# A change to a kernel

A Trainium2 kernel in Tile for eight cores. Each change is traced through the code before it is run; then its result is given, and at the end why.

## The inputs

From the reference program:

~~~python
kernel_name = 'mk_prb_d1_jaxref_r4_7df91a'
_drawn_inputs = setup_float32
def setup_float32(seed: int=0):
    np.random.seed(seed)
    _w = jnp.asarray
    def _L0_attn_setup():
        import math
        import jax, jax.numpy as jnp
        import numpy as np
        IN_F, OUT_F, HID = (1024, 1024, 1024)
        WINDOW, STRIPES = (6, 3)
        def make_sparse_mask(n_in=IN_F, n_out=OUT_F, window=WINDOW, stripes=STRIPES):
            m = np.zeros((n_in, n_out), dtype=np.float32)
            stride = int(math.sqrt(n_in))
            for k in range(stripes):
                ps = stride * k
                for i in range(0, n_in, window):
                    m[ps + i:ps + i + window, i:i + window] = 1.0
            mb = m.astype(bool)
            return jnp.asarray((mb | mb.T).astype(np.float32))
        key = jax.random.key(0)
        k1, k2, k3, k4 = jax.random.split(key, 4)
        scale = 1.0 / math.sqrt(IN_F)
        x = jax.random.normal(k1, (8, 192, IN_F), dtype=jnp.float32)
        w1 = jax.random.normal(k2, (HID, IN_F), dtype=jnp.float32) * scale
        w2 = jax.random.normal(k3, (OUT_F, HID), dtype=jnp.float32) * scale
        b2 = jax.random.normal(k4, (OUT_F,), dtype=jnp.float32) * scale
        return {'x': x, 'w1': w1, 'w2': w2, 'b2': b2, 'sparse_mask': make_sparse_mask()}
    _L0_attn_in = _L0_attn_setup()
    def _L0_ffn_setup():
        import jax, jax.numpy as jnp
        import numpy as np
        E4M3_MAX = 448.0
        E5M2_MAX = 57344.0
        EPS = 1e-12
        IN_FEATURES = 1024
        OUT_FEATURES = 1024
        BATCH, SEQ = (1, 512)
        def _amax_to_scale(amax, fp8_max):
            return fp8_max / jnp.maximum(amax, EPS)
        def _to_fp8_saturated(t, fp8_max, fp8_dtype):
            return jnp.clip(t, -fp8_max, fp8_max).astype(fp8_dtype)
        key = jax.random.key(0)
        kx, kw, kb = jax.random.split(key, 3)
        x = jax.random.normal(kx, (BATCH, SEQ, IN_FEATURES), dtype=jnp.float32)
        weight = jax.random.normal(kw, (OUT_FEATURES, IN_FEATURES), dtype=jnp.float32) * 0.02
        bias = jax.random.normal(kb, (OUT_FEATURES,), dtype=jnp.float32) * 0.02
        return {'x': x, 'weight': weight, 'bias': bias}
    _L0_ffn_in = _L0_ffn_setup()
    _d = {'L0_attn_x': _L0_attn_in['x'], 'L0_attn_w1': _L0_attn_in['w1'], 'L0_attn_w2': _L0_attn_in['w2'], 'L0_attn_b2': _L0_attn_in['b2'], 'L0_attn_sparse_mask': _L0_attn_in['sparse_mask'], 'L0_ffn_weight': _L0_ffn_in['weight'], 'L0_ffn_bias': _L0_ffn_in['bias']}
    _x0 = _d['L0_attn_x']
    _d['L0_attn_x'] = jax.random.normal(jax.random.fold_in(jax.random.key(0), 1), (8, 512, 1024), dtype=_x0.dtype)
    del _x0
    return _d
def setup_float32(seed=0):
    import zlib
    import numpy as np
    out = dict(_drawn_inputs(seed))
    spreads = {}
    factors = {'L0_attn_b2': 4.58, 'L0_ffn_bias': 3.428}
    for name, (base, spread) in spreads.items():
        noise = np.random.default_rng([zlib.crc32(name.encode()), seed]).standard_normal(out[name].shape)
        drawn = base * np.exp(spread * noise) if base else spread * noise
        out[name] = jnp.asarray(drawn.astype(out[name].dtype))
    for name, factor in factors.items():
        out[name] = (out[name] * factor).astype(out[name].dtype)
    return out
def setup_inputs():
    return {k: jnp.asarray(v).astype(jnp.bfloat16) for k, v in setup_float32(0).items()}
~~~

## The kernel

This version passes the check below.

~~~python
from concourse import bass, mybir
from concourse.libnrt import PhysicalAddress, get_dma_mask_from_physical, logical_to_physical_core_id
from concourse.masks import make_identity
F32 = mybir.dt.float32
BF = mybir.dt.bfloat16
ALU = mybir.AluOpType
ACT = mybir.ActivationFunctionType
AX = mybir.AxisListType
CORES = ("core_a", "core_b", "hbm")
C_X = float(2**21 + 1)
C_W = float(2**20 + 1)
def input_shard_spec():
    return {
        "L0_attn_x": (CORES, None, None),
        "L0_attn_w1": (None, "core_a"),
        "L0_attn_sparse_mask": ("core_a", None),
    }
def kernel(tc, ins, outs):
    nc = tc.nc
    x_d, w1_d, w2_d = ins["L0_attn_x"], ins["L0_attn_w1"], ins["L0_attn_w2"]
    b2_d, mask_d = ins["L0_attn_b2"], ins["L0_attn_sparse_mask"]
    fw_d, fb_d = ins["L0_ffn_weight"], ins["L0_ffn_bias"]
    out_d = outs[0]
    pieces = [(0, 0, 512), (0, 512, 512), (1, 0, 512), (1, 512, 512), (2, 0, 512), (2, 512, 512), (3, 0, 512),
              (3, 512, 256), (3, 768, 256)]
    with (
        tc.sbuf_pool(name="const", bufs=1) as cp,
        tc.sbuf_pool(name="work", bufs=2) as wp,
        tc.psum_pool(name="ptp", bufs=2) as ptp,
        tc.psum_pool(name="pacc", bufs=6) as pacc,
        tc.manual_schedule(),
    ):
        fw = cp.tile([128, 1024], BF, name="fw")
        x = [cp.tile([128, 1024], BF, name=f"x{i}") for i in range(4)]
        w2 = cp.tile([128, 2, 1024], BF, name="w2")
        w1 = [cp.tile([128, 2, 512], BF, name=f"w1_{k}") for k in range(4)]
        mask = cp.tile([128, 4, 2, 128], BF, name="mask")
        fbB = cp.tile([128, 1024], BF, name="fbB")
        b2B = cp.tile([128, 1024], BF, name="b2B")
        CI = [(c, m) for c in range(2) for m in range(2)]
        attn_mine = {cm: cp.tile([128, 2, 128], BF, name=f"attn_mine{cm[0]}{cm[1]}") for cm in CI}
        attn_all = {cm: cp.tile([128, 8, 2, 128], BF, name=f"attn_all{cm[0]}{cm[1]}") for cm in CI}
        fwT = cp.tile([128, 2, 8, 64], BF, name="fwT")
        wqT_mine = [cp.tile([128, 8, 64], BF, name=f"wqT_mine{c}") for c in range(2)]
        wqT_all = {cm: cp.tile([128, 8, 4, 64], BF, name=f"wqT_all{cm[0]}{cm[1]}") for cm in CI}
        wm_mine = cp.tile([128, 1], F32, name="wm_mine")
        wm_all = cp.tile([128, 8, 1], F32, name="wm_all")
        xm_mine = cp.tile([128, 1], F32, name="xm_mine")
        xm_all = cp.tile([128, 8, 1], F32, name="xm_all")
        o = [cp.tile([128, n], BF, name=f"o{j}") for j, (_, _, n) in enumerate(pieces)]
        o_all = [cp.tile([128, 7, n], BF, name=f"o_all{j}") for j, (_, _, n) in enumerate(pieces)]
        w1v = w1_d[:, :].rearrange("(k p) s -> p k s", p=128)
        maskv = mask_d[:, :].rearrange("(i p) t -> p i t", p=128)
        def load_x(eng, i):
            eng.dma_start(out=x[i][:], in_=x_d[0, i * 128 : (i + 1) * 128, :])
        def load_w1(eng, k):
            eng.dma_start(out=w1[k][:], in_=w1v[:, 2 * k : 2 * k + 2, :])
        def load_w2(c):
            nc.sync.dma_start(out=w2[:, c, :], in_=w2_d[bass.ds(quarter * 128 + c * 512, 128), :])
        def load_mask(c):
            nc.sync.dma_start(out=mask[:, :, c, :], in_=maskv[:, :, bass.ds(quarter * 128 + c * 512, 128)])
        load_x(nc.sync, 0)
        load_x(nc.scalar, 1)
        load_w1(nc.scalar, 0)
        pid = nc.sync.partition_id()
        quarter = pid % 4
        load_w2(0)
        load_w1(nc.sync, 1)
        load_w1(nc.scalar, 2)
        load_w1(nc.sync, 3)
        load_mask(0)
        for c in range(2):
            nc.sync.dma_start(out=fw[c * 64 : (c + 1) * 64, :], in_=fw_d[bass.ds(pid * 64 + c * 512, 64), :])
        load_w2(1)
        load_x(nc.sync, 2)
        load_mask(1)
        load_x(nc.sync, 3)
        warm = cp.tile([128, 512], BF, name="warm")
        nc.vector.memset(warm[:], 0.0)
        dummy = cp.tile([128, 8], BF, name="dummy")
        nc.scalar.activation(out=dummy[:], in_=warm[:, 0:8], func=ACT.Gelu)
        ident = cp.tile([128, 128], F32, name="ident")
        identb = cp.tile([128, 128], BF, name="identb")
        make_identity(nc, ident[:])
        nc.vector.tensor_copy(out=identb[:], in_=ident[:])
        ones = cp.tile([1, 128], F32, name="ones")
        nc.vector.memset(ones[:], 1.0)
        onesb = cp.tile([1, 128], BF, name="onesb")
        nc.vector.memset(onesb[:], 1.0)
        eps = cp.tile([128, 1], F32, name="eps")
        nc.vector.memset(eps[:], 1e-5)
        mhalf = cp.tile([128, 4], F32, name="mhalf")
        nc.vector.memset(mhalf[:], -0.5)
        def pe_warm(count):
            p = pacc.tile([128, 512], F32, name="acc")
            for _ in range(count):
                nc.tensor.matmul(p[:], warm[:, 0:128], warm[:], start=True, stop=True)
        stats = cp.tile([128, 4, 2, 6], F32, name="stats")
        mv = [cp.tile([128, 2], F32, name=f"mv{i}") for i in range(4)]
        rstd_t = cp.tile([128, 4], F32, name="rstd_t")
        nm_t = cp.tile([128, 4], F32, name="nm_t")
        rstd = [rstd_t[:, i : i + 1] for i in range(4)]
        nm = [nm_t[:, i : i + 1] for i in range(4)]
        nmr_t = cp.tile([128, 4], F32, name="nmr_t")
        nmr = [nmr_t[:, i : i + 1] for i in range(4)]
        ss_t = cp.tile([128, 4], F32, name="ss_t")
        xhi = cp.tile([128, 4], F32, name="xhi")
        xlo = cp.tile([128, 4], F32, name="xlo")
        g = [cp.tile([128, 2, 512], BF, name=f"g{i}") for i in range(4)]
        xnT = [cp.tile([128, 8, 128], BF, name=f"xnT{i}") for i in range(4)]
        xqT = [cp.tile([128, 8, 128], BF, name=f"xqT{i}") for i in range(4)]
        def partition_max(col, dst):
            p = pacc.tile([128, 512], F32, name="acc")
            nc.tensor.matmul(p[:, 0:128], col.to_broadcast([128, 128]), ident[:], start=True, stop=True)
            nc.vector.tensor_reduce(out=dst, in_=p[:, 0:128], axis=AX.X, op=ALU.max)
        def global_scale(all_, limit, name):
            m = cp.tile([128, 1], F32, name=name + "_m")
            nc.vector.tensor_reduce(out=m[:], in_=all_[:, :, 0], axis=AX.X, op=ALU.max)
            sc = cp.tile([128, 2], F32, name=name + "_s")
            nc.vector.tensor_scalar(out=sc[:, 1:2], in0=m[:], scalar1=1e-12, scalar2=1.0 / limit,
                                    op0=ALU.max, op1=ALU.mult)
            nc.vector.reciprocal(out=sc[:, 0:1], in_=sc[:, 1:2])
            return sc
        def rstd_ops(i):
            nc.gpsimd.tensor_tensor(out=rstd[i], in0=rstd[i], in1=mhalf[:, 0:1], op=ALU.pow)
            nc.gpsimd.tensor_tensor(out=nmr[i], in0=nm[i], in1=rstd[i], op=ALU.mult)
        def bn_half(i, h):
            nc.vector.bn_stats(out=stats[:, i, h, :], in_=x[i][:, h * 512 : (h + 1) * 512])
        def bn(i):
            bn_half(i, 0)
            bn_half(i, 1)
            bn_end(i)
        def bn_end(i):
            nc.vector.bn_aggr(out=mv[i][:], in_=stats[:, i, :, :])
            nc.vector.tensor_scalar(out=rstd[i], in0=mv[i][:, 1:2], scalar1=eps[:], scalar2=None, op0=ALU.add)
            nc.vector.tensor_scalar(out=nm[i], in0=mv[i][:, 0:1], scalar1=-1.0, scalar2=None, op0=ALU.mult)
            rstd_ops(i)
        def act_mean(i):
            nc.scalar.activation(out=fbB[:], in_=x[i][:], func=ACT.Identity, scale=-1.0 / 1024.0, accum_out=nm[i])
        def dve_mean(i):
            nc.vector.tensor_scalar(out=b2B[:], in0=x[i][:], scalar1=-1.0 / 1024.0, scalar2=None, op0=ALU.mult, op1=ALU.add,
                                    accum_out=nm[i])
        def act_square(i):
            nc.scalar.activation(out=fbB[:], in_=x[i][:], func=ACT.Square, bias=nm[i], accum_out=ss_t[:, i : i + 1])
        def act_stats_end(lo, hi):
            nc.gpsimd.tensor_scalar(out=rstd_t[:, lo:hi], in0=ss_t[:, lo:hi], scalar1=1.0 / 1024.0, scalar2=eps[:],
                                    op0=ALU.mult, op1=ALU.add)
            nc.gpsimd.tensor_tensor(out=rstd_t[:, lo:hi], in0=rstd_t[:, lo:hi], in1=mhalf[:, lo:hi], op=ALU.pow)
            nc.gpsimd.tensor_tensor(out=nmr_t[:, lo:hi], in0=nm_t[:, lo:hi], in1=rstd_t[:, lo:hi], op=ALU.mult)
        def extremes(i, junk):
            for dst, op in ((xhi, ALU.max), (xlo, ALU.min)):
                nc.vector.tensor_scalar(out=junk, in0=x[i][:], scalar1=nm[i], scalar2=None, op0=ALU.add, op1=op,
                                        accum_out=dst[:, i : i + 1])
        def row_amax():
            xcol = cp.tile([128, 1], F32, name="xcol")
            nc.vector.scalar_tensor_tensor(out=xhi[:], in0=xlo[:], scalar=-1.0, in1=xhi[:], op0=ALU.mult, op1=ALU.max)
            nc.vector.tensor_tensor_reduce(out=xlo[:], in0=xhi[:], in1=rstd_t[:], scale=1.0, scalar=0.0, op0=ALU.mult,
                                           op1=ALU.max, accum_out=xcol[:])
            return xcol
        xn = {}
        def normalize(i):
            xn[i] = wp.tile([128, 1024], BF, name="xn", bufs=2)
            nc.gpsimd.tensor_scalar(out=xn[i][:], in0=x[i][:], scalar1=rstd[i], scalar2=nmr[i],
                                    op0=ALU.mult, op1=ALU.add)
        def normalize_act(i):
            xn[i] = wp.tile([128, 1024], BF, name="xn", bufs=2)
            nc.scalar.activation(out=xn[i][:], in_=x[i][:], func=ACT.Identity, scale=rstd[i], bias=nmr[i])
        def transposes(src):
            p = ptp.tile([128, 8, 128], BF, name="tp")
            for k in range(8):
                nc.tensor.transpose(p[:, k, :], src[:, k * 128 : (k + 1) * 128], identb[:])
            return p
        def transpose8(src, dst):
            p = transposes(src)
            nc.scalar.copy(out=dst, in_=p[:])
        with tc.collective(
            replica_groups=[list(range(8))],
            shared_outs=[t[:] for t in [*attn_all.values(), *wqT_all.values(), wm_all, xm_all, *o_all]],
            sems=10 + len(pieces),
        ) as cc:
            s_wm, s_xm = cc.sems[:2]
            s_attn = dict(zip(CI, cc.sems[2:6]))
            s_wq = dict(zip(CI, cc.sems[6:10]))
            s_o = cc.sems[10:]
            def bcast(dst, src, sem):
                inc = cc.remote_dma_broadcast_einops(dst, src, remote_sem=sem, repeat="R p f -> S p R f")
                cc.wait_inc(sem, inc, acquire=[dst])
            pe_warm(12)
            bn(0)
            normalize(0)
            extremes(0, b2B[:])
            w2T = cp.tile([128, 2, 8, 128], BF, name="w2T")
            p = transposes(w2[:, 0, :])
            for h in range(2):
                nc.scalar.copy(out=w2T[:, 0, 4 * h : 4 * h + 4, :], in_=p[:, 4 * h : 4 * h + 4, :])
            pe_warm(5)
            bn(1)
            normalize(1)
            extremes(1, b2B[:])
            pa = {cm: pacc.tile([128, 512], F32, name="acc") for cm in CI}
            KS = [0, 1, 4, 5, 2, 3, 6, 7]
            def attn_mm(c, ks):
                def mm(i, k):
                    nc.tensor.matmul(pa[c, i // 2][:, i % 2 * 128 : i % 2 * 128 + 128],
                                     w1[k // 2][:, k % 2, i * 128 : (i + 1) * 128],
                                     w2T[:, c, k, :], start=(k == KS[0] and i % 2 == 0), stop=(k == KS[-1] and i % 2 == 1))
                for k in ks:
                    for i in range(4):
                        mm(i, k)
            def attn_mask(c, m):
                nc.vector.tensor_tensor(out=attn_mine[c, m][:], in0=pa[c, m][:, 0:256].rearrange("p (h t) -> p h t", h=2),
                                        in1=mask[:, 2 * m : 2 * m + 2, c, :], op=ALU.mult)
            def attn_send(c, m):
                bcast(attn_all[c, m][:].rearrange("p r h t -> p r (h t)"),
                      attn_mine[c, m][:].rearrange("p h t -> p (h t)"), s_attn[c, m])
            xb = [cp.tile([128, 2, 512], F32, name=f"xb{i}") for i in range(4)]
            def bias(i, c):
                cs = slice(c * 512, (c + 1) * 512)
                nc.gpsimd.tensor_tensor(out=xb[i][:, c, :], in0=x[i][:, cs], in1=fbB[:, cs], op=ALU.add)
            def y_start(i, c):
                return pacc.tile([128, 512], F32, name="acc")
            def y_part(p, i, c, lo, hi):
                for e in range(lo, hi):
                    m, a, h = e // 4, e // 2 % 2, e % 2
                    nc.tensor.matmul(p[:], xnT[i][:, 4 * a + 2 * m + h, :], attn_all[c, m][:, a * 4 : a * 4 + 4, h, :],
                                     start=(e == 0), stop=(e == 7))
            def y_piece(p, i, c, m):
                y_part(p, i, c, 4 * m, 4 * m + 4)
            def y_end(p, i, c):
                nc.vector.tensor_tensor(out=p[:], in0=p[:], in1=b2B[:, c * 512 : (c + 1) * 512], op=ALU.add)
                nc.scalar.activation(out=g[i][:, c, :], in_=p[:], func=ACT.Gelu)
            def y(i, c):
                p = y_start(i, c)
                for m in range(2):
                    y_piece(p, i, c, m)
                y_end(p, i, c)
            attn_mm(0, KS)
            for m in range(2):
                attn_mask(0, m)
                attn_send(0, m)
            transpose8(xn[0], xnT[0][:])
            wcol = cp.tile([128, 1], F32, name="wcol")
            nc.vector.tensor_reduce(out=wcol[:], in_=fw[:], axis=AX.X, op=ALU.max, apply_absolute_value=True)
            p = transposes(w2[:, 1, :])
            nc.vector.tensor_copy(out=w2T[:, 1, :, :], in_=p[:])
            p = transposes(fw)
            nc.scalar.copy(out=fwT[:].rearrange("p c k n -> p k c n"), in_=p[:].rearrange("p k (c n) -> p k c n", c=2))
            dve_mean(2)
            transpose8(xn[1], xnT[1][:])
            act_square(2)
            partition_max(wcol[:], wm_mine[:])
            bcast(wm_all[:], wm_mine[:], s_wm)
            attn_mm(1, KS)
            dve_mean(3)
            act_square(3)
            extremes(2, b2B[:])
            extremes(3, g[3][:].rearrange("p c n -> p (c n)"))
            for row, dst in ((fb_d, fbB), (b2_d, b2B)):
                nc.sync.dma_start(out=dst[:], in_=row[:].rearrange("(o t) -> o t", o=1).to_broadcast([128, 1024]))
            act_stats_end(2, 4)
            normalize(3)
            normalize_act(2)
            py = [y_start(i, 0) for i in range(2)]
            y_piece(py[0], 0, 0, 0)
            xcol = row_amax()
            y_piece(py[1], 1, 0, 0)
            y_part(py[0], 0, 0, 4, 6)
            ws = global_scale(wm_all, 448.0, "ws")
            wsc = cp.tile([128, 1], F32, name="wsc")
            nc.vector.tensor_scalar(out=wsc[:], in0=ws[:, 0:1], scalar1=C_W, scalar2=None, op0=ALU.mult)
            partition_max(xcol[:], xm_mine[:])
            bcast(xm_all[:], xm_mine[:], s_xm)
            for m in range(2):
                attn_mask(1, m)
                attn_send(1, m)
            fwTf = fwT[:].rearrange("p c k n -> p (c k n)")
            wt = wp.tile([128, 1024], F32, name="v", bufs=3)
            nc.scalar.activation(out=wt[:], in_=fwTf, func=ACT.Abs, scale=wsc[:])
            wv = wp.tile([128, 1024], F32, name="v", bufs=3)
            nc.vector.tensor_scalar(out=wv[:], in0=fwTf, scalar1=ws[:, 0:1], scalar2=None, op0=ALU.mult)
            wd = wp.tile([128, 1024], F32, name="d", bufs=1)
            def quant_w(c):
                cs = slice(c * 512, (c + 1) * 512)
                nc.vector.scalar_tensor_tensor(out=wd[:, cs], in0=wt[:, cs], scalar=C_W * 2.0**-6, in1=wv[:, cs],
                                               op0=ALU.max, op1=ALU.subtract)
                nc.vector.scalar_tensor_tensor(out=wqT_mine[c][:].rearrange("p k n -> p (k n)"), in0=wt[:, cs],
                                               scalar=C_W * 2.0**-6, in1=wd[:, cs], op0=ALU.max, op1=ALU.subtract)
            def send_w(c, m):
                bcast(wqT_all[c, m][:].rearrange("p r k n -> p r (k n)"),
                      wqT_mine[c][:, 4 * m : 4 * m + 4, :].rearrange("p k n -> p (k n)"), s_wq[c, m])
            y_part(py[0], 0, 0, 6, 8)
            transpose8(xn[2], xnT[2][:])
            quant_w(0)
            for m in range(2):
                send_w(0, m)
            y_piece(py[1], 1, 0, 1)
            transpose8(xn[3], xnT[3][:])
            quant_w(1)
            for m in range(2):
                send_w(1, m)
            xs = global_scale(xm_all, 57344.0, "xs")
            v_, q_ = {}, {}
            def quant_v(i):
                v_[i] = wp.tile([128, 1024], F32, name="v", bufs=3)
                src = xnT[i][:].rearrange("p k n -> p (k n)")
                if i == 0:
                    nc.vector.tensor_scalar(out=v_[i][:], in0=src, scalar1=xs[:, 0:1], scalar2=None, op0=ALU.mult)
                else:
                    nc.scalar.activation(out=v_[i][:], in_=src, func=ACT.Copy, scale=xs[:, 0:1])
            quant_v(0)
            p20 = y_start(2, 0)
            y_part(p20, 2, 0, 0, 8)
            for c in range(2):
                for i in range(4):
                    bias(i, c)
            inv = cp.tile([128, 1], F32, name="inv")
            d_ = {}
            def quant_d(i):
                d_[i] = wp.tile([128, 1024], F32, name="d", bufs=1)
                nc.vector.scalar_tensor_tensor(out=d_[i][:], in0=v_[i][:], scalar=C_X, in1=v_[i][:], op0=ALU.mult,
                                               op1=ALU.subtract)
            def quant_q(i, halves=1):
                q = xqT[i][:].rearrange("p k n -> p (k n)")
                n = 1024 // halves
                for h in range(halves):
                    hs = slice(h * n, (h + 1) * n)
                    nc.vector.scalar_tensor_tensor(out=q[:, hs], in0=v_[i][:, hs], scalar=C_X, in1=d_[i][:, hs],
                                                   op0=ALU.mult, op1=ALU.subtract)
            def quant(i, halves=1):
                quant_d(i)
                quant_q(i, halves)
            def residual(i, c):
                nc.vector.tensor_tensor(out=xb[i][:, c, :], in0=g[i][:, c, :], in1=xb[i][:, c, :], op=ALU.add)
            def ffn_piece(p, j, m):
                i, n0, n = pieces[j]
                c, r0, rn = n0 // 512, n0 % 512 // 64, n // 64
                for k in range(4):
                    nc.tensor.matmul(p[:, 0:n], xqT[i][:, 4 * m + k, :], wqT_all[c, m][:, r0 : r0 + rn, k, :],
                                     start=(m == 0 and k == 0), stop=(m == 1 and k == 3))
            def ffn_end(p, j):
                i, n0, n = pieces[j]
                nc.vector.scalar_tensor_tensor(out=o[j][:], in0=p[:, 0:n], scalar=inv[:],
                                               in1=xb[i][:].rearrange("p c n -> p (c n)")[:, n0 : n0 + n],
                                               op0=ALU.mult, op1=ALU.add)
            def ffn(j):
                p = pacc.tile([128, 512], F32, name="acc")
                for m in range(2):
                    ffn_piece(p, j, m)
                ffn_end(p, j)
            def y_block(i, c):
                p = y_start(i, c)
                for m in range(2):
                    y_piece(p, i, c, m)
                return p
            p30 = y_block(3, 0)
            quant(0, halves=2)
            nc.vector.tensor_tensor(out=inv[:], in0=xs[:, 1:2], in1=ws[:, 1:2], op=ALU.mult)
            quant_v(1)
            p01 = y_start(0, 1)
            f0 = pacc.tile([128, 512], F32, name="acc")
            y_part(p01, 0, 1, 0, 2)
            ffn_piece(f0, 0, 0)
            y_part(p01, 0, 1, 2, 4)
            ffn_piece(f0, 0, 1)
            y_part(p01, 0, 1, 4, 8)
            y_end(py[0], 0, 0)
            y_end(py[1], 1, 0)
            quant(1)
            residual(0, 0)
            quant_v(2)
            ffn_end(f0, 0)
            y_end(p01, 0, 1)
            residual(1, 0)
            y_end(p20, 2, 0)
            ffn(2)
            residual(0, 1)
            ffn(1)
            quant(2)
            quant_v(3)
            y_end(p30, 3, 0)
            residual(2, 0)
            ffn(4)
            p11 = y_block(1, 1)
            y_end(p11, 1, 1)
            quant_d(3)
            residual(1, 1)
            ffn(3)
            quant_q(3)
            residual(3, 0)
            ffn(6)
            p21 = y_block(2, 1)
            y_end(p21, 2, 1)
            residual(2, 1)
            ffn(5)
            p31 = y_block(3, 1)
            y_end(p31, 3, 1)
            residual(3, 1)
            for j in range(7, len(pieces)):
                ffn(j)
            def store(j, lo, hi, src):
                i, n0, n = pieces[j]
                nc.sync.dma_start(
                    out=out_d[lo:hi, i * 128 : (i + 1) * 128, n0 : n0 + n].rearrange("r p n -> p r n"), in_=src)
            for arm in tc.SwitchCoreId([mybir.EngineType.Pool, mybir.EngineType.SP], n=512):
                rank = arm.logical % 8
                node = arm.node_id_4
                phys = [logical_to_physical_core_id(arm.logical - rank + d, node, trn_type="TRN2") for d in range(8)]
                masks = [get_dma_mask_from_physical(phys[d], phys[0]) for d in range(8)]
                root = PhysicalAddress.from_phys(phys[0])
                for j in (0, 2, 1, 4, 3, 6, 5, 7, 8):
                    if rank:
                        cc.remote_dma(o_all[j][:, rank - 1, :], o[j][:], remote_sem=s_o[j], pid=root.pnc,
                                      routing_id=root.rid, dma_engine_mask=masks[rank])
                    else:
                        store(j, 0, 1, o[j][:].rearrange("p (r n) -> p r n", r=1))
                        cc.wait_inc(s_o[j], sum(m.bit_count() for m in masks[1:]), acquire=[o_all[j][:]])
                        store(j, 1, 8, o_all[j][:])
~~~

## The check

Each version is built for the chip and then run in the instruction-level simulator with its race detector on. The run must end, and the outputs must be finite and agree with the reference within bounds. A version can fail by a data race, a semaphore race, a deadlock, NaN or inf, wrong values, a read of memory that it has not written, or a refusal by the build. The simulator fills memory that was never written with NaN and refuses most reads of bytes that still belong to an earlier tile. Tile gives a tile its slot at its first write; tiles of one tag take their slots in the order in which the code first writes them, while other ready work may be reordered; a deadlock over slots is found when the kernel is built. The race detector takes semaphore waits and drains, with what follows from them, as order. Queue order serves between TensorE's matmuls and transposes, except in the row-tile case below; on another engine it does not order a compute instruction's write after an earlier compute instruction's read, whatever the distance. It also counts as data races, when nothing orders them, two engines on one PSUM bank and 32-partition quadrant, reads included; two matmuls from different row tiles of one tiling mode into one bank and quadrant; and two Pool instructions in which different Q7 cores both read or both write the same 16 partitions, the cores being counted from each operand's start partition. A wait on an engine's compute instruction covers its earlier compute instructions. Most reads of SBUF or PSUM bytes last written under another tensor's name are refused, padding included.

## Change 1, to the kernel above

~~~diff
--- before.py
+++ after.py
@@ -21,13 +21,13 @@
     b2_d, mask_d = ins["L0_attn_b2"], ins["L0_attn_sparse_mask"]
     fw_d, fb_d = ins["L0_ffn_weight"], ins["L0_ffn_bias"]
     out_d = outs[0]
-    pieces = [(0, 0, 512), (0, 512, 512), (1, 0, 512), (1, 512, 512), (2, 0, 512), (2, 512, 512), (3, 0, 512),
+    pieces = [(0, 0, 512), (1, 0, 512), (2, 0, 512), (3, 0, 512), (0, 512, 512), (1, 512, 512), (2, 512, 512),
               (3, 512, 256), (3, 768, 256)]
     with (
         tc.sbuf_pool(name="const", bufs=1) as cp,
         tc.sbuf_pool(name="work", bufs=2) as wp,
         tc.psum_pool(name="ptp", bufs=2) as ptp,
-        tc.psum_pool(name="pacc", bufs=6) as pacc,
+        tc.psum_pool(name="pacc", bufs=1) as pacc,
         tc.manual_schedule(),
     ):
         fw = cp.tile([128, 1024], BF, name="fw")
@@ -49,6 +49,8 @@
         xm_all = cp.tile([128, 8, 1], F32, name="xm_all")
         o = [cp.tile([128, n], BF, name=f"o{j}") for j, (_, _, n) in enumerate(pieces)]
         o_all = [cp.tile([128, 7, n], BF, name=f"o_all{j}") for j, (_, _, n) in enumerate(pieces)]
+        bank = [pacc.tile([128, 512], F32, name=f"bank{n}") for n in range(6)]
+        b2row = cp.tile([1, 1024], BF, name="b2row")
         w1v = w1_d[:, :].rearrange("(k p) s -> p k s", p=128)
         maskv = mask_d[:, :].rearrange("(i p) t -> p i t", p=128)
         def load_x(eng, i):
@@ -68,6 +70,7 @@
         load_w1(nc.sync, 1)
         load_w1(nc.scalar, 2)
         load_w1(nc.sync, 3)
+        nc.sync.dma_start(out=b2row[:], in_=b2_d[:].rearrange("(o t) -> o t", o=1))
         load_mask(0)
         for c in range(2):
             nc.sync.dma_start(out=fw[c * 64 : (c + 1) * 64, :], in_=fw_d[bass.ds(pid * 64 + c * 512, 64), :])
@@ -92,9 +95,8 @@
         mhalf = cp.tile([128, 4], F32, name="mhalf")
         nc.vector.memset(mhalf[:], -0.5)
         def pe_warm(count):
-            p = pacc.tile([128, 512], F32, name="acc")
             for _ in range(count):
-                nc.tensor.matmul(p[:], warm[:, 0:128], warm[:], start=True, stop=True)
+                nc.tensor.matmul(bank[5][:], warm[:, 0:128], warm[:], start=True, stop=True)
         stats = cp.tile([128, 4, 2, 6], F32, name="stats")
         mv = [cp.tile([128, 2], F32, name=f"mv{i}") for i in range(4)]
         rstd_t = cp.tile([128, 4], F32, name="rstd_t")
@@ -109,10 +111,10 @@
         g = [cp.tile([128, 2, 512], BF, name=f"g{i}") for i in range(4)]
         xnT = [cp.tile([128, 8, 128], BF, name=f"xnT{i}") for i in range(4)]
         xqT = [cp.tile([128, 8, 128], BF, name=f"xqT{i}") for i in range(4)]
-        def partition_max(col, dst):
-            p = pacc.tile([128, 512], F32, name="acc")
-            nc.tensor.matmul(p[:, 0:128], col.to_broadcast([128, 128]), ident[:], start=True, stop=True)
-            nc.vector.tensor_reduce(out=dst, in_=p[:, 0:128], axis=AX.X, op=ALU.max)
+        def partition_max(col, dst, n):
+            p = bank[5][:, n * 128 : (n + 1) * 128]
+            nc.tensor.matmul(p, col.to_broadcast([128, 128]), ident[:], start=False, stop=True, skip_group_check=True)
+            nc.vector.tensor_reduce(out=dst, in_=p, axis=AX.X, op=ALU.max)
         def global_scale(all_, limit, name):
             m = cp.tile([128, 1], F32, name=name + "_m")
             nc.vector.tensor_reduce(out=m[:], in_=all_[:, :, 0], axis=AX.X, op=ALU.max)
@@ -197,18 +199,19 @@
             bn(1)
             normalize(1)
             extremes(1, b2B[:])
-            pa = {cm: pacc.tile([128, 512], F32, name="acc") for cm in CI}
+            for i in range(3):
+                nc.tensor.matmul(bank[i][:], onesb[:], b2row[:, 0:512], start=True, stop=False)
             KS = [0, 1, 4, 5, 2, 3, 6, 7]
             def attn_mm(c, ks):
                 def mm(i, k):
-                    nc.tensor.matmul(pa[c, i // 2][:, i % 2 * 128 : i % 2 * 128 + 128],
+                    nc.tensor.matmul(bank[3 + c][:, i * 128 : i * 128 + 128],
                                      w1[k // 2][:, k % 2, i * 128 : (i + 1) * 128],
-                                     w2T[:, c, k, :], start=(k == KS[0] and i % 2 == 0), stop=(k == KS[-1] and i % 2 == 1))
+                                     w2T[:, c, k, :], start=(k == KS[0] and i == 0), stop=(k == KS[-1] and i == 3))
                 for k in ks:
                     for i in range(4):
                         mm(i, k)
             def attn_mask(c, m):
-                nc.vector.tensor_tensor(out=attn_mine[c, m][:], in0=pa[c, m][:, 0:256].rearrange("p (h t) -> p h t", h=2),
+                nc.vector.tensor_tensor(out=attn_mine[c, m][:], in0=bank[3 + c][:, m * 256 : m * 256 + 256].rearrange("p (h t) -> p h t", h=2),
                                         in1=mask[:, 2 * m : 2 * m + 2, c, :], op=ALU.mult)
             def attn_send(c, m):
                 bcast(attn_all[c, m][:].rearrange("p r h t -> p r (h t)"),
@@ -217,23 +220,15 @@
             def bias(i, c):
                 cs = slice(c * 512, (c + 1) * 512)
                 nc.gpsimd.tensor_tensor(out=xb[i][:, c, :], in0=x[i][:, cs], in1=fbB[:, cs], op=ALU.add)
-            def y_start(i, c):
-                return pacc.tile([128, 512], F32, name="acc")
+            def y_pre(p, c):
+                nc.scalar.copy(out=p[:], in_=b2B[:, c * 512 : (c + 1) * 512])
             def y_part(p, i, c, lo, hi):
                 for e in range(lo, hi):
                     m, a, h = e // 4, e // 2 % 2, e % 2
                     nc.tensor.matmul(p[:], xnT[i][:, 4 * a + 2 * m + h, :], attn_all[c, m][:, a * 4 : a * 4 + 4, h, :],
-                                     start=(e == 0), stop=(e == 7))
-            def y_piece(p, i, c, m):
-                y_part(p, i, c, 4 * m, 4 * m + 4)
-            def y_end(p, i, c):
-                nc.vector.tensor_tensor(out=p[:], in0=p[:], in1=b2B[:, c * 512 : (c + 1) * 512], op=ALU.add)
+                                     start=False, stop=(e == 7), skip_group_check=True)
+            def gelu(p, i, c):
                 nc.scalar.activation(out=g[i][:, c, :], in_=p[:], func=ACT.Gelu)
-            def y(i, c):
-                p = y_start(i, c)
-                for m in range(2):
-                    y_piece(p, i, c, m)
-                y_end(p, i, c)
             attn_mm(0, KS)
             for m in range(2):
                 attn_mask(0, m)
@@ -243,39 +238,35 @@
             nc.vector.tensor_reduce(out=wcol[:], in_=fw[:], axis=AX.X, op=ALU.max, apply_absolute_value=True)
             p = transposes(w2[:, 1, :])
             nc.vector.tensor_copy(out=w2T[:, 1, :, :], in_=p[:])
-            p = transposes(fw)
-            nc.scalar.copy(out=fwT[:].rearrange("p c k n -> p k c n"), in_=p[:].rearrange("p k (c n) -> p k c n", c=2))
             dve_mean(2)
             transpose8(xn[1], xnT[1][:])
             act_square(2)
-            partition_max(wcol[:], wm_mine[:])
+            partition_max(wcol[:], wm_mine[:], 0)
             bcast(wm_all[:], wm_mine[:], s_wm)
             attn_mm(1, KS)
+            p = transposes(fw)
             dve_mean(3)
             act_square(3)
+            nc.scalar.copy(out=fwT[:].rearrange("p c k n -> p k c n"), in_=p[:].rearrange("p k (c n) -> p k c n", c=2))
             extremes(2, b2B[:])
             extremes(3, g[3][:].rearrange("p c n -> p (c n)"))
             for row, dst in ((fb_d, fbB), (b2_d, b2B)):
                 nc.sync.dma_start(out=dst[:], in_=row[:].rearrange("(o t) -> o t", o=1).to_broadcast([128, 1024]))
             act_stats_end(2, 4)
             normalize(3)
-            normalize_act(2)
-            py = [y_start(i, 0) for i in range(2)]
-            y_piece(py[0], 0, 0, 0)
+            y_part(bank[0], 0, 0, 0, 4)
             xcol = row_amax()
-            y_piece(py[1], 1, 0, 0)
-            y_part(py[0], 0, 0, 4, 6)
+            y_part(bank[1], 1, 0, 0, 4)
+            y_part(bank[0], 0, 0, 4, 6)
             ws = global_scale(wm_all, 448.0, "ws")
             wsc = cp.tile([128, 1], F32, name="wsc")
             nc.vector.tensor_scalar(out=wsc[:], in0=ws[:, 0:1], scalar1=C_W, scalar2=None, op0=ALU.mult)
-            partition_max(xcol[:], xm_mine[:])
+            partition_max(xcol[:], xm_mine[:], 1)
             bcast(xm_all[:], xm_mine[:], s_xm)
-            for m in range(2):
-                attn_mask(1, m)
-                attn_send(1, m)
             fwTf = fwT[:].rearrange("p c k n -> p (c k n)")
             wt = wp.tile([128, 1024], F32, name="v", bufs=3)
             nc.scalar.activation(out=wt[:], in_=fwTf, func=ACT.Abs, scale=wsc[:])
+            normalize_act(2)
             wv = wp.tile([128, 1024], F32, name="v", bufs=3)
             nc.vector.tensor_scalar(out=wv[:], in0=fwTf, scalar1=ws[:, 0:1], scalar2=None, op0=ALU.mult)
             wd = wp.tile([128, 1024], F32, name="d", bufs=1)
@@ -288,17 +279,24 @@
             def send_w(c, m):
                 bcast(wqT_all[c, m][:].rearrange("p r k n -> p r (k n)"),
                       wqT_mine[c][:, 4 * m : 4 * m + 4, :].rearrange("p k n -> p (k n)"), s_wq[c, m])
-            y_part(py[0], 0, 0, 6, 8)
+            for i in range(4):
+                bias(i, 0)
+            y_part(bank[0], 0, 0, 6, 8)
+            gelu(bank[0], 0, 0)
             transpose8(xn[2], xnT[2][:])
             quant_w(0)
             for m in range(2):
                 send_w(0, m)
-            y_piece(py[1], 1, 0, 1)
+            for m in range(2):
+                attn_mask(1, m)
+                attn_send(1, m)
+            y_part(bank[1], 1, 0, 4, 8)
+            gelu(bank[1], 1, 0)
             transpose8(xn[3], xnT[3][:])
-            quant_w(1)
-            for m in range(2):
-                send_w(1, m)
+            y_pre(bank[3], 0)
             xs = global_scale(xm_all, 57344.0, "xs")
+            inv = cp.tile([128, 2], F32, name="inv")
+            nc.vector.tensor_tensor(out=inv[:], in0=xs[:], in1=ws[:], op=ALU.mult)
             v_, q_ = {}, {}
             def quant_v(i):
                 v_[i] = wp.tile([128, 1024], F32, name="v", bufs=3)
@@ -307,13 +305,8 @@
                     nc.vector.tensor_scalar(out=v_[i][:], in0=src, scalar1=xs[:, 0:1], scalar2=None, op0=ALU.mult)
                 else:
                     nc.scalar.activation(out=v_[i][:], in_=src, func=ACT.Copy, scale=xs[:, 0:1])
-            quant_v(0)
-            p20 = y_start(2, 0)
-            y_part(p20, 2, 0, 0, 8)
-            for c in range(2):
-                for i in range(4):
-                    bias(i, c)
-            inv = cp.tile([128, 1], F32, name="inv")
+            y_part(bank[2], 2, 0, 0, 8)
+            gelu(bank[2], 2, 0)
             d_ = {}
             def quant_d(i):
                 d_[i] = wp.tile([128, 1024], F32, name="d", bufs=1)
@@ -329,74 +322,70 @@
             def quant(i, halves=1):
                 quant_d(i)
                 quant_q(i, halves)
-            def residual(i, c):
-                nc.vector.tensor_tensor(out=xb[i][:, c, :], in0=g[i][:, c, :], in1=xb[i][:, c, :], op=ALU.add)
-            def ffn_piece(p, j, m):
+            def f_pre(p, j):
+                i, n0, n = pieces[j]
+                nc.scalar.activation(out=p[:, 0:n], in_=xb[i][:].rearrange("p c n -> p (c n)")[:, n0 : n0 + n],
+                                     func=ACT.Copy, scale=inv[:, 0:1])
+            def ffn_mm(p, j):
                 i, n0, n = pieces[j]
                 c, r0, rn = n0 // 512, n0 % 512 // 64, n // 64
-                for k in range(4):
-                    nc.tensor.matmul(p[:, 0:n], xqT[i][:, 4 * m + k, :], wqT_all[c, m][:, r0 : r0 + rn, k, :],
-                                     start=(m == 0 and k == 0), stop=(m == 1 and k == 3))
+                for m in range(2):
+                    for k in range(4):
+                        nc.tensor.matmul(p[:, 0:n], xqT[i][:, 4 * m + k, :], wqT_all[c, m][:, r0 : r0 + rn, k, :],
+                                         start=False, stop=(m == 1 and k == 3), skip_group_check=True)
             def ffn_end(p, j):
                 i, n0, n = pieces[j]
-                nc.vector.scalar_tensor_tensor(out=o[j][:], in0=p[:, 0:n], scalar=inv[:],
-                                               in1=xb[i][:].rearrange("p c n -> p (c n)")[:, n0 : n0 + n],
+                nc.vector.scalar_tensor_tensor(out=o[j][:], in0=p[:, 0:n], scalar=inv[:, 1:2],
+                                               in1=g[i][:].rearrange("p c n -> p (c n)")[:, n0 : n0 + n],
                                                op0=ALU.mult, op1=ALU.add)
-            def ffn(j):
-                p = pacc.tile([128, 512], F32, name="acc")
-                for m in range(2):
-                    ffn_piece(p, j, m)
+            def ffn(p, j):
+                ffn_mm(p, j)
                 ffn_end(p, j)
-            def y_block(i, c):
-                p = y_start(i, c)
-                for m in range(2):
-                    y_piece(p, i, c, m)
-                return p
-            p30 = y_block(3, 0)
+            quant_v(0)
             quant(0, halves=2)
-            nc.vector.tensor_tensor(out=inv[:], in0=xs[:, 1:2], in1=ws[:, 1:2], op=ALU.mult)
             quant_v(1)
-            p01 = y_start(0, 1)
-            f0 = pacc.tile([128, 512], F32, name="acc")
-            y_part(p01, 0, 1, 0, 2)
-            ffn_piece(f0, 0, 0)
-            y_part(p01, 0, 1, 2, 4)
-            ffn_piece(f0, 0, 1)
-            y_part(p01, 0, 1, 4, 8)
-            y_end(py[0], 0, 0)
-            y_end(py[1], 1, 0)
+            f_pre(bank[4], 0)
+            y_part(bank[3], 3, 0, 0, 8)
+            quant_w(1)
+            for m in range(2):
+                send_w(1, m)
+            for i in range(4):
+                bias(i, 1)
             quant(1)
-            residual(0, 0)
+            f_pre(bank[5], 1)
+            gelu(bank[3], 3, 0)
+            ffn(bank[4], 0)
             quant_v(2)
-            ffn_end(f0, 0)
-            y_end(p01, 0, 1)
-            residual(1, 0)
-            y_end(p20, 2, 0)
-            ffn(2)
-            residual(0, 1)
-            ffn(1)
+            y_pre(bank[0], 1)
+            f_pre(bank[1], 2)
+            ffn(bank[5], 1)
+            y_part(bank[0], 0, 1, 0, 8)
             quant(2)
             quant_v(3)
-            y_end(p30, 3, 0)
-            residual(2, 0)
-            ffn(4)
-            p11 = y_block(1, 1)
-            y_end(p11, 1, 1)
-            quant_d(3)
-            residual(1, 1)
-            ffn(3)
-            quant_q(3)
-            residual(3, 0)
-            ffn(6)
-            p21 = y_block(2, 1)
-            y_end(p21, 2, 1)
-            residual(2, 1)
-            ffn(5)
-            p31 = y_block(3, 1)
-            y_end(p31, 3, 1)
-            residual(3, 1)
-            for j in range(7, len(pieces)):
-                ffn(j)
+            gelu(bank[0], 0, 1)
+            y_pre(bank[2], 1)
+            f_pre(bank[3], 3)
+            ffn(bank[1], 2)
+            y_part(bank[2], 1, 1, 0, 8)
+            quant(3)
+            gelu(bank[2], 1, 1)
+            f_pre(bank[4], 4)
+            f_pre(bank[5], 5)
+            ffn(bank[3], 3)
+            ffn(bank[4], 4)
+            y_pre(bank[0], 1)
+            ffn(bank[5], 5)
+            f_pre(bank[1], 6)
+            y_part(bank[0], 2, 1, 0, 8)
+            gelu(bank[0], 2, 1)
+            y_pre(bank[2], 1)
+            ffn(bank[1], 6)
+            f_pre(bank[3], 7)
+            f_pre(bank[4], 8)
+            y_part(bank[2], 3, 1, 0, 8)
+            gelu(bank[2], 3, 1)
+            ffn(bank[3], 7)
+            ffn(bank[4], 8)
             def store(j, lo, hi, src):
                 i, n0, n = pieces[j]
                 nc.sync.dma_start(
@@ -407,7 +396,7 @@
                 phys = [logical_to_physical_core_id(arm.logical - rank + d, node, trn_type="TRN2") for d in range(8)]
                 masks = [get_dma_mask_from_physical(phys[d], phys[0]) for d in range(8)]
                 root = PhysicalAddress.from_phys(phys[0])
-                for j in (0, 2, 1, 4, 3, 6, 5, 7, 8):
+                for j in range(len(pieces)):
                     if rank:
                         cc.remote_dma(o_all[j][:, rank - 1, :], o[j][:], remote_sem=s_o[j], pid=root.pnc,
                                       routing_id=root.rid, dma_engine_mask=masks[rank])
~~~

### Trace

1. Hunks in order.
- `pieces` reordered: four c=0 pieces, then c=1; 7 and 8 stay 256 wide. `pacc` goes to bufs=1.
- Six named `bank` tiles; `b2row` [1,1024] BF, with a sync DMA.
- `pe_warm` writes bank 5; `partition_max` uses 128-column slices of bank 5 with `start=False`.
- K=1 seed matmuls into banks 0..2; `attn_mm`/`attn_mask` use bank 3+c.
- `y_pre` (ScalarE seed), `y_part` with `start=False`, `gelu` replaces `y_end`.
- fw transpose and copy moved later; `normalize_act(2)`, `attn_mask(1,m)` and the biases moved.
- `quant_w(1)` and its sends move below `quant(0, halves=2)` and `quant_v(1)`. This touches tags `v` (3 slots) and `d` (1 slot).
- `inv` becomes two columns; `f_pre` and `ffn_mm` are new; the tail is rescheduled over the six banks; the store order is 0..8.

2. Space. Six fp32 [128,512] tiles are 6 × 2 KiB banks, and `ptp` has two tiles of 8·128·2 = 2048 bytes, so eight banks in all. SBUF grows by about 2 KiB for `b2row`. The big tiles come to about 203,000 bytes per partition with it, against about 208 KiB, and the remaining tiles are small columns. It fits.

3. Do the `start=False` matmuls in bank 5 meet defined values? `pe_warm(12)` and `pe_warm(5)` write all 512 columns with `start=True` from zeroed `warm`, so the data are 0 and the bits set. Slice 0 (columns 0..127) and slice 1 (128..255) each receive one accumulation onto 0. The result equals the old one. Closed by `nc.vector.memset(warm[:], 0.0)`.

4. Banks 0..2: `nc.tensor.matmul(bank[i][:], onesb[:], b2row[:, 0:512], start=True, stop=False)` writes 128 partitions × 512 columns with b2. `b2row` is filled by its own DMA and `onesb` by memset. `y_part` then adds e=0..7. The three seeds all sit at row 0 and go to different banks. Values close.

5. Banks 3 and 4: `start=(k == KS[0] and i == 0)` clears the bank's bits at k=0, i=0. Then i=1,2,3 at k=0 find clear bits and overwrite, and k=1 onwards adds. All 512 columns end with bits set. `attn_mask` reads m·256..m·256+255, the columns of i=2m and 2m+1. The values match the old pair of tiles.

6. Is a nonzero ScalarE seed lost? The Trainium skill's PSUM page says ScalarE writes leave the bits alone, and a matmul without `first_mm` adds where the bit is set. Every seeded bank has had 512 columns written by TensorE: bank 3 and 4 by `attn_mm`, 5 by `pe_warm`, 0..2 by step 4. No later `start=True` touches them. So `y_pre(bank[3], 0)`, `f_pre(bank[4], 0)`, and the last `f_pre(bank[4], 8)` (256 columns) all seed correctly. Closed.

7. Arithmetic: `inv` column 0 is the product of the scales and column 1 the product of their inverses. The bank holds xb·S + q·w; times 1/S, plus g, gives x+bias+ffn+g. `xb` no longer receives g, and `ffn_end` reads g directly. With the new `pieces`, j=0..3 use c=0 and j=4..8 use c=1, and each `gelu(…, i, c)` comes before the matching `ffn_end`. Operands are legal: ScalarE writes fp32 PSUM and Pool only SBUF. Values close.

8. Bank reuse: bank 0 is read by `gelu(bank[0], 0, 0)` before `y_pre(bank[0], 1)`; bank 4 by both `attn_mask(1,m)` before `f_pre(bank[4], 0)`; bank 5 by the second `partition_max` before `f_pre(bank[5], 1)`. Tile sees the same named tile in each case and supplies the waits. No unordered pair is found.

9. Tag `tp`: order w2[0], xn0, w2[1], xn1, fw, xn2, xn3. fw takes the slot of w2[1], already copied; xn2 takes that of xn1; xn3 takes fw's slot after its copy. Tag `xn`: 0, 1, 3, 2, where both reused slots have had their transposes issued. Both close.

10. Tag `d`, `bufs=1`. `wd` is allocated and first written in `quant_w(0)`, in `wd[:, cs]` for columns 0..511. Its last accesses are in `quant_w(1)`: the write of columns 512..1023 and the read by the second `scalar_tensor_tensor`. In the old text, `quant_w(1)` preceded `quant(0, halves=2)`. Now the text runs `quant_v(0)`, `quant(0, halves=2)`, `quant_v(1)`, `f_pre`, `y_part`, `quant_w(1)`. Is the single slot free when `d_[0]` is first written in `quant_d(0)`? The release of `wd` depends on all its accessors, `quant_w(1)` among them. `quant_d(0)` is a VectorE instruction, and `quant_w(1)` is on the same VectorE, written behind it. So `quant_d(0)` waits for the slot, and the slot waits for instructions queued behind `quant_d(0)`. That is a cycle on one strict FIFO queue.

11. Can reordering break it? `quant_w(1)` needs only `wt`, `wv`, `wd` and `wqT_mine[1]`, so a scheduler free to hoist it could run it first. The kernel opens `tc.manual_schedule()`, which by its name keeps the written order; its definition is not printed. In the written order nothing ever releases the slot.

12. Tag `v`, three slots: wt, wv, v0 occupy all. `quant_v(1)` needs a fourth. v0's slot would free after `quant_q(0)`, but that sits behind the blocked `quant_d(0)`; wt and wv free only after `quant_w(1)`. So this tag supplies no way out and may add a second wait.

13. Remote traffic: each core sends wqT pieces in the same order, and `store` and `remote_dma` use the same j index on both sides. Semaphore increments are unchanged. No fault here.

14. Weighing: the values of the PSUM seeding, the riskiest-looking part, hold by steps 3 to 6. The first fault met is the one-slot `d` cycle of step 10, which holds whenever VectorE keeps the written order, and slot deadlocks appear at build. The remaining doubt is whether the scheduler may hoist `quant_w(1)`. The forecast is a deadlock.

Verdict before the run: it deadlocks (chance of passing: 13 in 100).

### Result

The version deadlocked.

~~~text
concourse.bass_interp.DeadlockException: Deadlock detected!
Tile v_514 (needed by I-515, InstActivation from kernel.py::307) is waiting for a slot of tag 'v' (without tag= or offset=, a tile's tag is its name) of pool 'work' (bufs=3); all of that tag's slots are held by v_440, v_444, v_508.
Tile d_510 (needed by I-511, InstTensorScalarPtr from kernel.py::313) is waiting for a slot of tag 'd' (without tag= or offset=, a tile's tag is its name) of pool 'work' (bufs=1); all of that tag's slots are held by d_446.
If the tiles on a line above must be live at the same time, raise bufs= for their tag or give some of them another tag.
Core 0, ins I-512, InstTensorScalarPtr from kernel.py::320 deadlocked waiting for instruction I-511, InstTensorScalarPtr from kernel.py::313 to complete in instruction I-512
Core 0, ins I-513, InstTensorScalarPtr from kernel.py::320 deadlocked waiting for instruction I-511, InstTensorScalarPtr from kernel.py::313 to complete in instruction I-513
Core 0, ins I-513, InstTensorScalarPtr from kernel.py::320 deadlocked waiting for instruction I-512, InstTensorScalarPtr from kernel.py::320 to start in instruction I-513
Core 0, ins I-516, InstActivation from kernel.py::327 deadlocked waiting for instruction I-515, InstActivation from kernel.py::307 to start in instruction I-516
Core 0, ins I-525, InstTensorScalarPtr from kernel.py::275 deadlocked waiting for instruction I-513, InstTensorScalarPtr from kernel.py::320 to start in instruction I-525
Core 0, ins I-526, InstTensorScalarPtr from kernel.py::277 deadlocked waiting for instruction I-525, InstTensorScalarPtr from kernel.py::275 to complete in instruction I-526
Core 0, ins I-527, InstRemoteDMABroadcastHostgenTriggerAnt from kernel.py::188 deadlocked waiting for instruction I-526, InstTensorScalarPtr from kernel.py::277 to complete in instruction I-527
[cut]
~~~

## Why change 1 failed

Another version passed the same check. Against the failing version:

~~~diff
--- before.py
+++ after.py
@@ -200,7 +200,7 @@
             normalize(1)
             extremes(1, b2B[:])
             for i in range(3):
-                nc.tensor.matmul(bank[i][:], onesb[:], b2row[:, 0:512], start=True, stop=False)
+                nc.tensor.matmul(bank[i][:], onesb[:], b2row[:, 0:512], start=True, stop=True)
             KS = [0, 1, 4, 5, 2, 3, 6, 7]
             def attn_mm(c, ks):
                 def mm(i, k):
@@ -264,12 +264,12 @@
             partition_max(xcol[:], xm_mine[:], 1)
             bcast(xm_all[:], xm_mine[:], s_xm)
             fwTf = fwT[:].rearrange("p c k n -> p (c k n)")
-            wt = wp.tile([128, 1024], F32, name="v", bufs=3)
+            wt = wp.tile([128, 1024], F32, name="v", bufs=4)
             nc.scalar.activation(out=wt[:], in_=fwTf, func=ACT.Abs, scale=wsc[:])
             normalize_act(2)
-            wv = wp.tile([128, 1024], F32, name="v", bufs=3)
+            wv = wp.tile([128, 1024], F32, name="v", bufs=4)
             nc.vector.tensor_scalar(out=wv[:], in0=fwTf, scalar1=ws[:, 0:1], scalar2=None, op0=ALU.mult)
-            wd = wp.tile([128, 1024], F32, name="d", bufs=1)
+            wd = wp.tile([128, 1024], F32, name="d", bufs=2)
             def quant_w(c):
                 cs = slice(c * 512, (c + 1) * 512)
                 nc.vector.scalar_tensor_tensor(out=wd[:, cs], in0=wt[:, cs], scalar=C_W * 2.0**-6, in1=wv[:, cs],
@@ -299,7 +299,7 @@
             nc.vector.tensor_tensor(out=inv[:], in0=xs[:], in1=ws[:], op=ALU.mult)
             v_, q_ = {}, {}
             def quant_v(i):
-                v_[i] = wp.tile([128, 1024], F32, name="v", bufs=3)
+                v_[i] = wp.tile([128, 1024], F32, name="v", bufs=4)
                 src = xnT[i][:].rearrange("p k n -> p (k n)")
                 if i == 0:
                     nc.vector.tensor_scalar(out=v_[i][:], in0=src, scalar1=xs[:, 0:1], scalar2=None, op0=ALU.mult)
@@ -309,7 +309,7 @@
             gelu(bank[2], 2, 0)
             d_ = {}
             def quant_d(i):
-                d_[i] = wp.tile([128, 1024], F32, name="d", bufs=1)
+                d_[i] = wp.tile([128, 1024], F32, name="d", bufs=2)
                 nc.vector.scalar_tensor_tensor(out=d_[i][:], in0=v_[i][:], scalar=C_X, in1=v_[i][:], op0=ALU.mult,
                                                op1=ALU.subtract)
             def quant_q(i, halves=1):
~~~

The change moves `quant_w(1)` below `quant(0, halves=2)` and `quant_v(1)`, while tag `d` keeps `bufs=1` and tag `v` keeps `bufs=3`. `quant_w(0)` first writes `wd`, which takes the only `d` slot. `quant_w(1)` still reads and writes `wd`, so that slot is not released until it has run. `quant_d(0)` asks for `d_[0]` before then: the message has d_510 waiting on d_446. I-511 waits for the slot, I-512 and I-513 wait on I-511, I-525 (kernel.py::275, by the diff's line numbers the first instruction of `quant_w`, here of `quant_w(1)`) waits for I-513 to start, and I-526 waits on I-525. The holder's last use is thus behind the waiter.

Tag `v` adds a second wait, which hangs on the first cycle: `wt`, `wv` and `v_[0]` fill three slots (v_440, v_444, v_508), and `quant_v(1)` asks for a fourth, v_514. `wt` and `wv` are read by `quant_w(1)`, `v_[0]` by the blocked `quant`. Neither of these VectorE blocks needs `quant_v(1)`, which runs on ScalarE, so by the code a second `d` slot would let them run and free the `v` slots.

In the kernel before the change, `quant_w(1)` stood ahead of `quant_v(0)`, so one and three slots sufficed. The repair's `bufs=2` for `d` and `bufs=4` for `v` give the overlapping tiles their own slots, which cures both waits. The message decides the case: all slots of the tag are held. The `stop=True` edit plays no part in it.

On a chip. The build stops while the instructions are being ordered, so no program exists and nothing reaches a chip.

The trace in hindsight. The forecast was right, and by the right cause. Step 10 decided it: `wd` stays live until `quant_w(1)`, and `quant_d(0)` needs its one slot first. Step 12 found the second wait, on tag `v`, and the message confirms that wait; as the step says, it stands behind the blocked `quant_d(0)` and `quant_w(1)`. The passing version has four `v` slots and two `d` slots, so it has neither wait.

Step 11 rested on the name of `tc.manual_schedule()`, whose definition is not printed; the result settles that doubt, since I-525 waits for I-513 to start and `quant_w(1)` was not hoisted. The pass of the repaired version leaves steps 3 to 7 uncontradicted in the simulator, step 4 only with `stop=True` in place of the `stop=False` it quotes.

To carry over. When a block is moved later under a manual schedule, check each pool tag it still uses: if another tile of that tag is now first written while the moved block's tile and others hold all the slots, that write waits, and it deadlocks when the moved block stands behind it on the same engine's queue and none of the others' slots can come free before it; one more slot for the tag removes the wait.
